# A change to a kernel

A Trainium2 kernel in raw Bass. Each change is traced through the code before it is run; then its result is given, and at the end why.

## The inputs

From the reference program:

~~~python
kernel_name = 'mk_decoder_postln_d1_seqx_r4_93de76'
~~~

The reference program's inputs, by name, type and shape:

~~~text
x: float32 [8, 256, 512]
ctx_2048: float32 [8, 256, 512]
L0_attn_Wq: float32 [512, 512]
L0_attn_Wk: float32 [512, 512]
L0_attn_Wv: float32 [512, 512]
L0_attn_Wo: float32 [512, 512]
L0_attn_Wdown: float32 [32, 32]
L0_attn_Wup: float32 [32, 32]
L0_xattn_decay: float32 [1, 16, 1]
L0_ffn_gate_cp: float32 [8134]
L0_ffn_up_cp: float32 [8134]
L0_ffn_down_cp: float32 [8134]
~~~

## The kernel

This version passes the check below. Parts that the changes do not touch are left out, as marked.

~~~python
import numpy as np
import concourse.bass as bass
from concourse import mybir
from contextlib import ExitStack
F32 = mybir.dt.float32
F32R = mybir.dt.float32r
U8 = mybir.dt.uint8
I32 = mybir.dt.int32
ALU = mybir.AluOpType
ACT = mybir.ActivationFunctionType
AX = mybir.AxisListType
P = 128
B, T, D = 8, 256, 512
H, DH = 16, 32
NTOK = B * T
TT = T // P
KT = D // P
MT = H * DH // P
HG = P // DH
INTER = 2048
EPS = 1e-5
NS = INTER * D
NC = max(16, int(NS / 128.9))
ROWS = NS // D
RT = ROWS // P
CELLS = D // P
WIN = 9
WIDE = 14
DRIFT = WIDE - WIN + 1
TGRP = 4
PAD = 8
TAPS = 6
CHUNK = 256
NCHUNK = INTER // CHUNK
JT = CHUNK // P
NB = NTOK // 512
def spline_tables():
# ... lines 38 to 41 left out
    I = (s0 * num) // den
# ... lines 43 to 46 left out
    L = I[:, 0]
# ... lines 48 to 72 left out
    U = np.zeros((P, CELLS, 2, P))
# ... lines 74 to 81 left out
TILESTEP = 4 * P * D * (NC - 1) // (NS - 1) // 4
GRPBASE = [(g * TGRP * P * D * (NC - 1)) // (NS - 1) for g in range(RT // TGRP)]
def attend(dve, sem, value):
    if not (isinstance(value, int) and value <= 0):
        dve.wait_ge(sem, value)
def build(nc, x_d, ctx_d, wq_d, wk_d, wv_d, wo_d, wdown_d, wup_d, decay_d, gate_d, up_d, down_d,
          coef_d, sel_d, u_d, mask_d, out_d):
    top = ExitStack()
    def sem(name):
        return top.enter_context(nc.semaphore(name))
    def sb(stack, name, shape, dt=F32):
        return stack.enter_context(nc.sbuf_tensor(name, shape, dt))
# ... lines 94 to 96 left out
    cps_d = nc.dram_tensor("padded_control_points", [3, PAD + NC + PAD], F32).ap()
    x2_d = nc.dram_tensor("x2", [P, NTOK // P, D], F32).ap()
    with top:
        bank = [top.enter_context(nc.psum_tensor(f"bank{i}", [P, 512], F32)) for i in range(8)]
        ident = sb(top, "ident", [P, P])
# ... lines 102 to 111 left out
        ffn(nc, sem, sb, bank, ident, half, splD, powers, mask_d, x2_d, out_v)
def setup(nc, sem, sb, bank, ident, splD, powers, half, wgt, cps_d,
          wq_d, wk_d, wv_d, wo_d, wdown_d, wup_d, gate_d, up_d, down_d, coef_d, sel_d, u_d):
    tmp = ExitStack()
# ... lines 116 to 128 left out
    dst = [sb(tmp, f"spline_coef_rows_{n}", [P, RT, P]) for n in range(3)]
# ... lines 130 to 137 left out
    with nc.Block() as block:
        def copy_coef(copy, i, eng):
            n, g = divmod(i, 4)
            src = bank[6 + i % 2][:]
            if n < 2:
                o = splD[n][:, g * 512:(g + 1) * 512]
            else:
                o = splD[n][:].rearrange("p (q o) -> p o q", q=4)[:, g * P:(g + 1) * P, :]
                src = src.rearrange("p (o q) -> p o q", q=4)
            copy(o, src).then_inc(s_dTc[i % 2], 1)
        @block.sync
        def _(sp):
            for n, (src) in enumerate((gate_d, up_d, down_d)):
                sp.dma_start(cps_d[n:n + 1, PAD:PAD + NC], src.rearrange("(a n) -> a n", a=1)).then_inc(s_pad, 16)
                for at, c in ((0, 0), (PAD + NC, NC - 1)):
                    end = bass.AP(src.tensor, c, [[0, 1], [0, PAD], [1, 1]])
                    sp.dma_start(cps_d[n:n + 1, at:at + PAD].rearrange("a (n c) -> a n c", c=1), end).then_inc(s_pad, 16)
            for n, src in zip("qk", (wq_d, wk_d)):
                sp.dma_start(raw[n][:], src.rearrange("(m p) d -> p m d", p=P)).then_inc(s_raw[n], 16)
            sp.dma_start(sel_words[:], sel_d).then_inc(s_coef, 16)
            sp.dma_start(coef[:], coef_d).then_inc(s_coef, 16)
            sp.wait_ge(s_pad, 9 * 16)
            for n in range(3):
                for g in range(RT // TGRP):
                    src = bass.AP(cps_d.tensor, n * (PAD + NC + PAD) + PAD + GRPBASE[g] - 2 - (DRIFT - 1) + 1,
                                  [[4, P], [TILESTEP, TGRP], [1, WIDE]])
                    sp.dma_start(wide[:, n, g * TGRP:(g + 1) * TGRP, :], src).then_inc(s_wide, 16)
        @block.gpsimd
        def _(pool):
            nc.gpsimd.memset(ident[:], 0.0).then_inc(s_ident0, 1)
            for i, v in enumerate((EPS, 1e-36, -0.5)):
                nc.gpsimd.memset(half[:, i, :], v)
            pool.wait_ge(s_ident0, 1)
            nc.gpsimd.affine_select(out=ident[:], in_=ident[:], compare_op=ALU.not_equal, fill=1.0,
                                    base=0, pattern=[[-1, P]], channel_multiplier=1).then_inc(s_ident, 1)
        @block.scalar
        def _(act):
            act.wait_ge(s_zero, 2)
            for src, dst_ in ((wdown_d, diag_down), (wup_d, diag_up)):
                for g in range(HG):
                    act.dma_start(dst_[g * DH:(g + 1) * DH, g * DH:(g + 1) * DH], src).then_inc(s_diag, 16)
            for n, src in zip("vo", (wv_d, wo_d)):
                act.dma_start(raw[n][:], src.rearrange("(m p) d -> p m d", p=P)).then_inc(s_raw[n], 16)
            act.dma_start(u_f[:], u_d).then_inc(s_u, 16)
            for i in range(16):
                if i >= 12:
                    act.wait_ge(s_woT, i - 11)
                    nc.scalar.copy(woT[:, i - 12, :], bank[4 + i % 2][:]).then_inc(s_woTc, 1)
            for i in range(16):
                act.wait_ge(s_fold, i + 1)
                n = "qkvo"[i // 4]
                if n == "q":
                    nc.scalar.mul(wgt[n][0][:, i % 4, :], bank[i % 4][:], float(DH) ** -0.5).then_inc(s_hi, 1)
                else:
                    nc.scalar.copy(wgt[n][0][:, i % 4, :], bank[i % 4][:]).then_inc(s_hi, 1)
            for i in range(0, 12, 2):
                act.wait_ge(s_dT, i + 1)
                copy_coef(nc.scalar.copy, i, act)
        @block.tensor
        def _(pe):
            pe.wait_ge(s_ident, 1)
            pe.wait_ge(s_raw["o"], 16)
            for m in range(MT):
                if m >= 2:
                    pe.wait_ge(s_woTc, m - 1)
                for k in range(KT):
                    last = nc.tensor.transpose(bank[4 + m % 2][:, k * P:(k + 1) * P], raw["o"][:, k, m * P:(m + 1) * P], ident[:])
                last.then_inc(s_woT, 1)
            pe.wait_ge(s_diag, 2 * HG * 16)
            for i in range(12):
                n, k = "qkv"[i // 4], i % 4
                if k == 0:
                    pe.wait_ge(s_raw[n], 16)
                if i >= 4:
                    pe.wait_ge(s_lo, i - 3)
                for m in range(MT):
                    last = nc.tensor.matmul(bank[k][:, m * P:(m + 1) * P], raw[n][:, m, k * P:(k + 1) * P],
                                            diag_down[:], start=True, stop=True)
                last.then_inc(s_fold, 1)
            pe.wait_ge(s_woTc, MT)
            pe.wait_ge(s_upT, 1)
            for m in range(MT):
                pe.wait_ge(s_lo, 12 + m - 3)
                nc.tensor.matmul(bank[m][:], diag_upT[:], woT[:, m, :], start=True, stop=True).then_inc(s_fold, 1)
            for i in range(12):
                n, g = divmod(i, 4)
                pe.wait_ge(s_dlo, n + 1)
                if i >= 2:
                    pe.wait_ge(s_dTc[i % 2], i // 2)
                for k in range(4):
                    last = nc.tensor.transpose(bank[6 + i % 2][:, k * P:(k + 1) * P], dst[n][:, 4 * g + k, :], ident[:])
                last.then_inc(s_dT, 1)
        @block.vector
        def _(dve):
            nc.vector.memset(diag_down[:], 0.0).then_inc(s_zero, 1)
            nc.vector.memset(diag_up[:], 0.0).then_inc(s_zero, 1)
            dve.wait_ge(s_diag, 2 * HG * 16)
            nc.vector.transpose(diag_upT[:], diag_up[:]).then_inc(s_upT, 1)
            dve.wait_ge(s_u, 16)
            nc.vector.tensor_copy(powers[:], u_f[:])
            for i in range(16):
                dve.wait_ge(s_hi, i + 1)
                n = "qkvo"[i // 4]
                hi, lo = wgt[n]
                nc.vector.scalar_tensor_tensor(lo[:, i % 4, :], bank[i % 4][:], float(DH) ** -0.5 if n == "q" else 1.0,
                                               hi[:, i % 4, :].bitcast(F32), ALU.mult, ALU.subtract).then_inc(s_lo, 1)
            dve.wait_ge(s_coef, 32)
            dve.wait_ge(s_wide, 12 * 16)
            for n in range(3):
                src = wide[:, n, :, :]
                nc.vector.tensor_copy(win[:, n, :, :], src[:, :, DRIFT - 1:DRIFT - 1 + WIN]).then_inc(s_win, 1)
                for d in range(1, DRIFT):
                    dve.wait_ge(s_win, n * DRIFT + d)
                    m = sel[:, d, :].rearrange("p (t o) -> p t o", o=1).to_broadcast([P, RT, WIN])
                    nc.vector.copy_predicated(win[:, n, :, :], m, src[:, :, DRIFT - 1 - d:DRIFT - 1 - d + WIN]).then_inc(s_win, 1)
            for n in range(3):
                dve.wait_ge(s_win, (n + 1) * DRIFT)
                for k in range(TAPS):
                    o = dsum[:, n, :, :] if k == 0 else dmul[:, k % 2, :, :]
                    w = win[:, n, :, k:k + CELLS].rearrange("p t (c o) -> p t c o", o=1).to_broadcast([P, RT, CELLS, 8])
                    if k >= 3:
                        dve.wait_ge(s_add, n * (TAPS - 1) + k - 2)
                    elif n:
                        dve.wait_ge(s_add, n * (TAPS - 1))
                    nc.vector.tensor_tensor(o.rearrange("p t (c e) -> p t c e", e=8),
                                            w, coef[:, k, :, :].rearrange("p t (c e) -> p t c e", e=8), ALU.mult).then_inc(s_mul, 1)
                    if k:
                        dve.wait_ge(s_mul, n * TAPS + k + 1)
                        if k > 1:
                            dve.wait_ge(s_add, n * (TAPS - 1) + k - 1)
                        nc.vector.tensor_tensor(dsum[:, n, :, :], dsum[:, n, :, :], o, ALU.add).then_inc(s_add, 1)
                dve.wait_ge(s_add, (n + 1) * (TAPS - 1))
                src = dsum[:, n, :, :].rearrange("p t (c o e) -> p (t c) o e", o=1, e=4).to_broadcast([P, RT * 8, 2, 4])
                o = dst[n][:].rearrange("p t (c r e) -> p (t c) r e", r=4, e=4)
                nc.vector.tensor_copy(o[:, :, 0:2, :].bitcast(F32R), src).then_inc(s_dhi, 1)
                dve.wait_ge(s_dhi, n + 1)
                nc.vector.tensor_tensor(o[:, :, 2:4, :].bitcast(F32R), src, o[:, :, 0:2, :], ALU.subtract).then_inc(s_dlo, 1)
            for i in range(1, 12, 2):
                dve.wait_ge(s_dT, i + 1)
                copy_coef(nc.vector.tensor_copy, i, dve)
    tmp.close()
def attention(nc, sem, sb, bank, ident, const, wgt, x_v, ctx_v, decay_d, x2_d):
    S, PJ, MI = bank[0:4], bank[4:7], bank[7]
    xin = sb("xin", [P, TT, D])
    xres = sb("xres", [P, TT, D])
    xT = sb("xT_hi", [P, KT, T], F32R), sb("xT_lo", [P, KT, T], F32R)
    stage = sb("qk_hi", [P, 2, T], F32R), sb("qk_lo", [P, 2, T], F32R)
    stack = sb("qk_stack", [P, MT, HG, 2, T], F32R)
    V = sb("V", [P, TT, D])
    probs = sb("probs", [P, HG, TT, T])
    probsT = sb("probsT", [P, HG, TT, T])
    nmax = sb("minus_max", [P, HG, TT])
    rsum = sb("row_sum", [P, TT, HG])
    rinv = sb("row_sum_inverse", [P, TT, P])
    Rb = sb("inverse_by_query", [P, T])
    y = sb("heads_out", [P, T])
    yT = sb("yT_hi", [P, MT, T], F32R), sb("yT_lo", [P, MT, T], F32R)
    cin = sb("ctx_in", [P, TT, D])
    csq = sb("ctx_squared_T", [P, KT, T])
    rsT = sb("recurrence_T", [P, KT, T])
    rs1 = sb("recurrence_plus_one", [P, TT, D])
    r1 = sb("residual", [P, TT, D])
    x2s = sb("x2_out", [P, TT, D])
    dec = sb("decay", [P, KT])
    st6 = sb("bn_stats", [P, 2, TT, 6])
    mv = sb("mean_var", [P, 2, TT, 2])
    ve = sb("var_eps", [P, 2, TT])
    rstd = sb("rstd", [P, 2, TT])
    behind = sb("behind", [P, 1])
    size, size1, scl, mu, q1, q2, keep, rkeep, e1, e2, e3 = (
        sb(n, [P, TT]) for n in "size size_one scale scaled_size q1 q2 keep rstd_kept eps1 eps2 eps3".split())
    names = ("xin xres ctx dec "
             "xt q k v s t r y ct rs o "
             "xh qh kh vc exp pta ra yh csq rs1 "
             "xl max ql kl ptv yv yl rinv scan r1 bn1 mv1 x1 t2 bn2 mv2 x2 "
             "size size1 scl ts keep rkeep "
             "ve1 rstd1 e1 e2 e3 ve2 rstd2 x2st").split()
    s = {n: sem(f"a_{n}") for n in names}
    s_stk = [sem(f"a_stack{m}") for m in range(MT)]
    NSTK = 24 * 16
    def inc(ins, name, by=1):
        ins.then_inc(s[name], by)
    def wait(eng, name, value):
        attend(eng, s[name], value)
    def pe_xt(pe, nb):
        wait(pe, "xin", 16 * nb + 16)
        for kp in range(2):
            wait(pe, "ptv", 8 * (nb - 1))
            wait(pe, "xl", 2 * nb - 2 + kp + 1)
            for k2 in range(2):
                for t in range(TT):
                    k = 2 * kp + k2
                    last = nc.tensor.transpose(S[2 + kp][:, k2 * T + t * P:k2 * T + (t + 1) * P],
                                               xin[:, t, k * P:(k + 1) * P], ident[:])
            inc(last, "xt")
    def three(pe, out, w, x, first, last):
        (wh, wl), (xh, xl) = w, x
        nc.tensor.matmul(out, wh, xh, start=first, stop=False)
        nc.tensor.matmul(out, wh, xl, start=False, stop=False)
        return nc.tensor.matmul(out, wl, xh, start=False, stop=last)
    def pe_qk(pe, nb, m):
        if m == 0:
            wait(pe, "xh", 2 * nb + 2)
            wait(pe, "xl", 2 * nb + 2)
            wait(pe, "r1", 2 * (nb - 1))
        for i, (n, low) in enumerate((("q", "ql"), ("k", "kl"))):
            wait(pe, low, 4 * nb + m)
            for k in range(KT):
                last = three(pe, PJ[i][:, 0:T], [w[:, k, m * P:(m + 1) * P] for w in wgt[n]],
                             [x[:, k, :] for x in xT], k == 0, k == KT - 1)
            inc(last, n)
    def pe_v(pe, nb):
        for t in range(TT):
            wait(pe, "ql" if t == 0 else "kl", 4 * nb + 4)
            for k in range(KT):
                last = three(pe, PJ[t][:], [x[:, k, t * P:(t + 1) * P] for x in xT],
                             [w[:, k, :] for w in wgt["v"]], k == 0, k == KT - 1)
            inc(last, "v")
    def pe_s(pe, b, m):
        pe.wait_ge(s_stk[m], NSTK * b + NSTK)
        if m == 0:
            wait(pe, "rs1", 2 * b)
            wait(pe, "xh", 2 * b + 4) if not isinstance(b, int) or b < B - 1 else None
            wait(pe, "xl", 2 * b + 4) if not isinstance(b, int) or b < B - 1 else None
        for g in range(HG):
            wait(pe, "pta" if g < 2 else "ptv", 8 * b + 2 * m)
            for t in range(TT):
                last = nc.tensor.matmul(S[g][:, t * T:(t + 1) * T], stack[:, m, g, 0, t * P:(t + 1) * P],
                                        stack[:, m, g, 1, :], start=True, stop=True)
            inc(last, "s")
    def pe_t(pe, b, m):
        for g in range(HG):
            wait(pe, "exp", 32 * b + 8 * m + 2 * g + 2)
            for kt in range(TT):
                for t in range(TT):
                    last = nc.tensor.transpose(S[g][:, kt * T + t * P:kt * T + (t + 1) * P],
                                               probs[:, g, t, kt * P:(kt + 1) * P], ident[:])
            inc(last, "t")
        wait(pe, "rinv", 4 * b + m + 1)
        wait(pe, "yv", 4 * b + m)
        for t in range(TT):
            last = nc.tensor.transpose(MI[:, T + t * P:T + (t + 1) * P], rinv[:, t, :], ident[:])
        inc(last, "r")
    def pe_pv(pe, b, m):
        wait(pe, "ra", 4 * b + m + 1)
        if m == 0:
            wait(pe, "vc", 2 * b + 2)
        for kt in range(TT):
            for g in range(HG):
                if kt == 0:
                    wait(pe, "pta" if g < 2 else "ptv", 8 * b + 2 * m + g % 2 + 1)
                h = HG * m + g
                last = nc.tensor.matmul(MI[g * DH:(g + 1) * DH, 0:T], V[:, kt, h * DH:(h + 1) * DH],
                                        probsT[:, g, kt, :], start=kt == 0, stop=kt == TT - 1)
        inc(last, "y")
    def pe_ct(pe, b, kp):
        if kp == 0:
            wait(pe, "ctx", 16 * b + 16)
        wait(pe, "csq", 2 * b + kp)
        for k2 in range(2):
            for t in range(TT):
                k = 2 * kp + k2
                last = nc.tensor.transpose(PJ[2][:, k2 * T + t * P:k2 * T + (t + 1) * P],
                                           cin[:, t, k * P:(k + 1) * P], ident[:])
        inc(last, "ct")
    def pe_rs(pe, b):
        wait(pe, "scan", 4 * b + 4)
        wait(pe, "pta", 8 * b + 8)
        for t in range(TT):
            for k in range(KT):
                last = nc.tensor.transpose(S[t][:, k * P:(k + 1) * P], rsT[:, k, t * P:(t + 1) * P], ident[:])
            inc(last, "rs")
    def pe_o(pe, b, last_batch):
        wait(pe, "yh", 4 * b + 4)
        wait(pe, "yl", 4 * b + 4)
        for t in range(TT):
            if not last_batch:
                wait(pe, "vc", 2 * b + 2 + t + 1)
            for m in range(MT):
                last = three(pe, PJ[t][:], [v[:, m, t * P:(t + 1) * P] for v in yT],
                             [w[:, m, :] for w in wgt["o"]], m == 0, m == MT - 1)
            inc(last, "o")
    def pe_batch(pe, b, proj=True, xt=True):
        for m in range(MT):
            pe_s(pe, b, m)
            if m < 2:
                pe_ct(pe, b, m)
            if proj:
                pe_qk(pe, b + 1, m)
            pe_t(pe, b, m)
            pe_pv(pe, b, m)
        pe_rs(pe, b)
        if proj:
            pe_v(pe, b + 1)
        if xt:
            pe_xt(pe, b + 2)
        pe_o(pe, b, not proj)
    def act_xh(act, nb):
        for kp in range(2):
            wait(act, "xt", 2 * nb + kp + 1)
            if kp == 0:
                wait(act, "v", 2 * nb)
            inc(nc.scalar.copy(xT[0][:, 2 * kp:2 * kp + 2, :], S[2 + kp][:].rearrange("p (k t) -> p k t", k=2)), "xh")
    def act_qkh(act, nb, m):
        for i, n in enumerate("qk"):
            wait(act, n, 4 * nb + m + 1)
            if i == 0:
                if m:
                    act.wait_ge(s_stk[m - 1], NSTK * nb + NSTK)
                else:
                    attend(act, s_stk[MT - 1], NSTK * nb)
            inc(nc.scalar.copy(stage[0][:, i, :], PJ[i][:, 0:T]), n + "h")
    def act_v(act, nb):
        for t in range(TT):
            wait(act, "v", 2 * nb + t + 1)
            wait(act, "y", 4 * nb)
            inc(nc.scalar.copy(V[:, t, :], PJ[t][:]), "vc")
    def act_exp(act, b, m):
        for g in range(HG):
            wait(act, "max", 16 * b + 4 * m + g + 1)
            for t in range(TT):
                inc(nc.scalar.activation(probs[:, g, t, :], S[g][:, t * T:(t + 1) * T], ACT.Exp,
                                         bias=nmax[:, g, t:t + 1], accum_out=rsum[:, t, g:g + 1]), "exp")
    def act_yh(act, b, m):
        wait(act, "yv", 4 * b + m + 1)
        if m == 0:
            wait(act, "o", 2 * b)
        inc(nc.scalar.copy(yT[0][:, m, :], y[:]), "yh")
    def act_batch(act, b, proj=True, xt=True):
        for m in range(MT):
            act_exp(act, b, m)
            if m:
                act_yh(act, b, m - 1)
            if m < 2:
                wait(act, "ct", 2 * b + m + 1)
                wait(act, "scan", 4 * b)
                inc(nc.scalar.activation(csq[:, 2 * m:2 * m + 2, :], PJ[2][:].rearrange("p (k t) -> p k t", k=2),
                                         ACT.Square), "csq")
            if proj:
                act_qkh(act, b + 1, m)
            for g in range(2):
                wait(act, "t", 16 * b + 4 * m + g + 1)
                inc(nc.scalar.copy(probsT[:, g, :, :], S[g][:].rearrange("p (k t) -> p k t", k=2)), "pta")
            wait(act, "r", 4 * b + m + 1)
            inc(nc.scalar.copy(Rb[:], MI[:, T:2 * T]), "ra")
        act_yh(act, b, MT - 1)
        for t in range(TT):
            wait(act, "rs", 2 * b + t + 1)
            wait(act, "t2", 2 * b)
            inc(nc.scalar.activation(rs1[:, t, :], S[t][:], ACT.Copy, bias=1.0), "rs1")
        if proj:
            act_v(act, b + 1)
        if xt:
            act_xh(act, b + 2)
    def dve_xl(dve, nb):
        for kp in range(2):
            wait(dve, "xh", 2 * nb + kp + 1)
            inc(nc.vector.tensor_tensor(xT[1][:, 2 * kp:2 * kp + 2, :], S[2 + kp][:].rearrange("p (k t) -> p k t", k=2),
                                        xT[0][:, 2 * kp:2 * kp + 2, :].bitcast(F32), ALU.subtract), "xl")
    def dve_qkl(dve, nb, m):
        for i, n in enumerate("qk"):
            wait(dve, n + "h", 4 * nb + m + 1)
            inc(nc.vector.tensor_tensor(stage[1][:, i, :], PJ[i][:, 0:T], stage[0][:, i, :].bitcast(F32),
                                        ALU.subtract), n + "l")
    def dve_y(dve, b, m):
        wait(dve, "y", 4 * b + m + 1)
        wait(dve, "ra", 4 * b + m + 1)
        wait(dve, "yl", 4 * b + m)
        inc(nc.vector.tensor_tensor(y[:], MI[:, 0:T], Rb[:], ALU.mult), "yv")
    def dve_yl(dve, b, m):
        wait(dve, "yh", 4 * b + m + 1)
        inc(nc.vector.tensor_tensor(yT[1][:, m, :], y[:], yT[0][:, m, :].bitcast(F32), ALU.subtract), "yl")
    def norm_stats(dve, b, i, ready):
        for t in range(TT):
            wait(dve, ready, 2 * b + t + 1)
            inc(nc.vector.bn_stats(st6[:, i, t, :], r1[:, t, :]), f"bn{i + 1}")
        wait(dve, f"x{i + 1}", 2 * b)
        wait(dve, f"bn{i + 1}", 2 * b + 2)
        nc.vector.memset(behind[:], 0.0)
        for t in range(TT):
            inc(nc.vector.bn_aggr(mv[:, i, t, :], st6[:, i, t, :]), f"mv{i + 1}")
    def norm_apply(dve, b, i, out, inverse):
        for t in range(TT):
            inc(nc.vector.tensor_scalar(out[:, t, :], r1[:, t, :], mv[:, i, t, 0:1], inverse[:, t:t + 1],
                                        ALU.subtract, ALU.mult), f"x{i + 1}")
    def dve_norms(dve, b, part):
        if part == 0:
            norm_stats(dve, b, 0, "r1")
        elif part == 1:
            wait(dve, "rstd1", b + 1)
            norm_apply(dve, b, 0, r1, rstd[:, 0, :])
            wait(dve, "rs1", 2 * b + 2)
            for t in range(TT):
                wait(dve, "x1", 2 * b + t + 1)
                inc(nc.vector.tensor_tensor(r1[:, t, :], r1[:, t, :], rs1[:, t, :], ALU.mult), "t2")
        elif part == 2:
            wait(dve, "t2", 2 * b + 2)
            inc(nc.vector.tensor_reduce(size[:], r1[:], AX.X, ALU.max, apply_absolute_value=True), "size")
            wait(dve, "size", b + 1)
            inc(nc.vector.tensor_scalar(size1[:], size[:], 1.0, None, ALU.max), "size1")
            wait(dve, "size1", b + 1)
            wait(dve, "e1", b)
            inc(nc.vector.reciprocal(scl[:], size1[:]), "scl")
            wait(dve, "scl", b + 1)
            for t in range(TT):
                inc(nc.vector.tensor_scalar(r1[:, t, :], r1[:, t, :], scl[:, t:t + 1], None, ALU.mult), "ts")
            norm_stats(dve, b, 1, "ts")
            inc(nc.vector.tensor_scalar(mu[:], size1[:], 2.0 ** -64, None, ALU.mult), "keep")
            wait(dve, "mv2", 2 * b + 2)
            wait(dve, "keep", 4 * b + 1)
            inc(nc.vector.tensor_tensor(q1[:], mv[:, 1, :, 1], mu[:], ALU.mult), "keep")
            wait(dve, "keep", 4 * b + 2)
            inc(nc.vector.tensor_tensor(q2[:], q1[:], mu[:], ALU.mult), "keep")
            wait(dve, "keep", 4 * b + 3)
            inc(nc.vector.tensor_scalar(keep[:], q2[:], 1.0 / D, None, ALU.is_lt), "keep")
        else:
            wait(dve, "rstd2", b + 1)
            wait(dve, "keep", 4 * b + 4)
            inc(nc.vector.tensor_tensor(rkeep[:], rstd[:, 1, :], keep[:], ALU.mult), "rkeep")
            wait(dve, "rkeep", b + 1)
            wait(dve, "x2st", 16 * b)
            norm_apply(dve, b, 1, x2s, rkeep)
    def dve_batch(dve, b, proj=True, xt=True, post=True):
        for m in range(MT):
            for g in range(HG):
                wait(dve, "s", 16 * b + 4 * m + g + 1)
                inc(nc.vector.tensor_reduce(nmax[:, g, :], S[g][:].rearrange("p (t k) -> p t k", t=TT),
                                            AX.X, ALU.max, negate=True), "max")
            if m:
                dve_y(dve, b, m - 1)
            if m:
                dve_yl(dve, b, m - 1)
            if proj:
                dve_qkl(dve, b + 1, m)
            wait(dve, "exp", 32 * b + 8 * m + 8)
            wait(dve, "r", 4 * b + m)
            src = rsum[:].rearrange("p t (g o) -> p t g o", o=1).to_broadcast([P, TT, HG, DH])
            inc(nc.vector.reciprocal(rinv[:].rearrange("p t (g o) -> p t g o", g=HG), src), "rinv")
            for g in range(2, HG):
                wait(dve, "t", 16 * b + 4 * m + g + 1)
                inc(nc.vector.tensor_copy(probsT[:, g, :, :], S[g][:].rearrange("p (k t) -> p k t", k=2)), "ptv")
            if m == 2:
                wait(dve, "csq", 2 * b + 2)
                wait(dve, "rs", 2 * b)
                for k in range(KT):
                    inc(nc.vector.tensor_tensor_scan(rsT[:, k, :], dec[:, k:k + 1].to_broadcast([P, T]),
                                                     csq[:, k, :], 0.0, ALU.mult, ALU.add), "scan")
            if post:
                dve_norms(dve, b - 1, m)
        dve_y(dve, b, MT - 1)
        dve_yl(dve, b, MT - 1)
        if xt:
            dve_xl(dve, b + 2)
        wait(dve, "xres", 16 * b + 16)
        if post:
            wait(dve, "x2", 2 * b)
        for t in range(TT):
            wait(dve, "o", 2 * b + t + 1)
            inc(nc.vector.tensor_tensor(r1[:, t, :], PJ[t][:], xres[:, t, :], ALU.add), "r1")
    def pool_rstd1(pool, b):
        wait(pool, "mv1", 2 * b + 2)
        inc(nc.gpsimd.tensor_tensor(ve[:, 0, :], mv[:, 0, :, 1], const[:, 0, :], ALU.add), "ve1")
        wait(pool, "ve1", b + 1)
        inc(nc.gpsimd.tensor_tensor(rstd[:, 0, :], ve[:, 0, :], const[:, 2, :], ALU.pow), "rstd1")
    def pool_rstd2(pool, b):
        wait(pool, "scl", b + 1)
        inc(nc.gpsimd.tensor_tensor(e1[:], scl[:], scl[:], ALU.mult), "e1")
        wait(pool, "e1", b + 1)
        inc(nc.gpsimd.tensor_tensor(e2[:], e1[:], const[:, 0, :], ALU.mult), "e2")
        wait(pool, "e2", b + 1)
        inc(nc.gpsimd.tensor_tensor(e3[:], e2[:], const[:, 1, :], ALU.add), "e3")
        wait(pool, "e3", b + 1)
        wait(pool, "mv2", 2 * b + 2)
        inc(nc.gpsimd.tensor_tensor(ve[:, 1, :], mv[:, 1, :, 1], e3[:], ALU.add), "ve2")
        wait(pool, "ve2", b + 1)
        inc(nc.gpsimd.tensor_tensor(rstd[:, 1, :], ve[:, 1, :], const[:, 2, :], ALU.pow), "rstd2")
    def sp_stack(sp, nb, m):
        wait(sp, "kl", 4 * nb + m + 1)
        hi, lo = stage
        for g in range(HG):
            src, dst = slice(g * DH, (g + 1) * DH), lambda j: slice(j * DH, (j + 1) * DH)
            for j, q, k in ((0, hi, hi), (1, lo, hi), (2, hi, lo), (3, lo, lo)):
                if q is k:
                    sp.dma_start(stack[dst(j), m, g, :, :].bitcast(F32), q[src, :, :].bitcast(F32)).then_inc(s_stk[m], 16)
                else:
                    sp.dma_start(stack[dst(j), m, g, 0, :].bitcast(F32), q[src, 0, :].bitcast(F32)).then_inc(s_stk[m], 16)
                    sp.dma_start(stack[dst(j), m, g, 1, :].bitcast(F32), k[src, 1, :].bitcast(F32)).then_inc(s_stk[m], 16)
    def at(v, b):
        return v[:, bass.ds(b, 1), :, :].rearrange("p o t d -> p (o t) d")
    def sp_batch(sp, b, proj=True):
        for m in range(MT):
            if proj:
                sp_stack(sp, b + 1, m)
    def pool_batch(pool, b, proj=True, xt=True, post=True):
        wait(pool, "r1", 2 * b)
        inc(pool.dma_start(xres[:], at(x_v, b)), "xres", 16)
        if xt:
            wait(pool, "xt", 2 * b + 4)
            inc(pool.dma_start(xin[:], at(x_v, b + 2)), "xin", 16)
        if post:
            pool_rstd1(pool, b - 1)
        if proj:
            wait(pool, "ct", 2 * b + 2)
            inc(pool.dma_start(cin[:], at(ctx_v, b + 1)), "ctx", 16)
        if post:
            pool_rstd2(pool, b - 1)
            pool_store(pool, b - 1)
    def pool_store(pool, b):
        wait(pool, "x2", 2 * b + 2)
        inc(pool.dma_start(x2_d[:, bass.ds(2 * b, 2), :], x2s[:]), "x2st", 16)
    with nc.Block() as block:
        @block.tensor
        def _(pe):
            pe_xt(pe, 0)
            for m in range(MT):
                pe_qk(pe, 0, m)
            pe_v(pe, 0)
            pe_xt(pe, 1)
            pe_batch(pe, 0)
            with pe.Fori(1, B - 2) as b:
                pe_batch(pe, b)
            pe_batch(pe, B - 2, xt=False)
            pe_batch(pe, B - 1, proj=False, xt=False)
        @block.scalar
        def _(act):
            act_xh(act, 0)
            for m in range(MT):
                act_qkh(act, 0, m)
            act_v(act, 0)
            act_xh(act, 1)
            act_batch(act, 0)
            with act.Fori(1, B - 2) as b:
                act_batch(act, b)
            act_batch(act, B - 2, xt=False)
            act_batch(act, B - 1, proj=False, xt=False)
        @block.vector
        def _(dve):
            dve_xl(dve, 0)
            for m in range(MT):
                dve_qkl(dve, 0, m)
            dve_xl(dve, 1)
            wait(dve, "dec", 4 * 16)
            dve_batch(dve, 0, post=False)
            with dve.Fori(1, B - 2) as b:
                dve_batch(dve, b)
            dve_batch(dve, B - 2, xt=False)
            dve_batch(dve, B - 1, proj=False, xt=False)
            for part in range(4):
                dve_norms(dve, B - 1, part)
        @block.gpsimd
        def _(pool):
            inc(pool.dma_start(xin[:], at(x_v, 0)), "xin", 16)
            inc(pool.dma_start(cin[:], at(ctx_v, 0)), "ctx", 16)
            wait(pool, "xt", 2)
            inc(pool.dma_start(xin[:], at(x_v, 1)), "xin", 16)
            pool_batch(pool, 0, post=False)
            with pool.Fori(1, B - 2) as b:
                pool_batch(pool, b)
            pool_batch(pool, B - 2, xt=False)
            pool_batch(pool, B - 1, proj=False, xt=False)
            pool_rstd1(pool, B - 1)
            pool_rstd2(pool, B - 1)
            pool_store(pool, B - 1)
            wait(pool, "x2st", 16 * B)
        @block.sync
        def _(sp):
            for g in range(HG):
                src = bass.AP(decay_d.tensor, g, [[0, DH], [HG, KT], [1, 1]])
                inc(sp.dma_start(dec[g * DH:(g + 1) * DH, :].rearrange("p (k o) -> p k o", o=1), src,
                                 allow_slow_non_contiguous=True), "dec", 16)
            for m in range(MT):
                sp_stack(sp, 0, m)
            sp_batch(sp, 0)
            with sp.Fori(1, B - 2) as b:
                sp_batch(sp, b)
            sp_batch(sp, B - 2)
def ffn(nc, sem, sb_, bank, ident, const, splD, powers, mask_d, x2_d, out_v):
    st = ExitStack()
    def sb(*a):
        return sb_(st, *a)
    mask_words = sb("piece_mask", [P, CELLS * ROWS // 4], I32)
    mask = mask_words[:].bitcast(U8).rearrange("p (t r) -> p t r", t=CELLS)
    acc = sb("acc", [P, NTOK // P, D])
    xT = sb("x2T_hi", [P, KT, NTOK], F32R), sb("x2T_lo", [P, KT, NTOK], F32R)
    gu = [(sb(f"gate_up_hi{i}", [P, 2, CELLS, CHUNK], F32R), sb(f"gate_up_lo{i}", [P, 2, CELLS, CHUNK], F32R)) for i in range(2)]
    dn = [(sb(f"down_hi{i}", [P, JT, D], F32R), sb(f"down_lo{i}", [P, JT, D], F32R)) for i in range(2)]
    wt = sb("weights", [P, 2, CHUNK])
# ... lines 725 to 735 left out
    G, U, Dn, WA, WB = bank[0], bank[1], bank[2:6], bank[6], bank[7]
    names = ("mask acc xt xh xl "
             "wg wd "
             "wga wda "
             "wgs wds "
             "mg md "
             "wgh wdh wgl wdl "
             "g u d silu hm hh hl add bn mv ve rstd y out").split()
    s = {n: sem(f"f_{n}") for n in names}
    def inc(ins, name, by=1):
        ins.then_inc(s[name], by)
    def wait(eng, name, value):
        attend(eng, s[name], value)
    def pe_wg(pe, c, n):
        wait(pe, "wds", NB * c + n)
        for piece, bk in ((0, WA), (1, WB)):
            for w in range(2):
                last = nc.tensor.matmul(bk[:, w * CHUNK:(w + 1) * CHUNK], powers[:, n, piece, :],
                                        splD[w][:, bass.ds(c * CHUNK, CHUNK)], start=True, stop=True)
        inc(last, "wg")
    def down_cell(u, n):
        return JT * u + n // 2, n % 2
    def pe_wd(pe, q, u, c, n):
        wait(pe, "wgs", NB * c + n + 1)
        t, hf = down_cell(u, n)
        for piece, bk in ((0, WA), (1, WB)):
            last = nc.tensor.matmul(bk[:, 0:CHUNK], powers[:, t, piece, :],
                                    splD[2][:, bass.ds(q * D + hf * CHUNK, CHUNK)], start=True, stop=True)
        inc(last, "wd")
    def act_wa(act, c, n):
        wait(act, "wg", NB * c + n + 1)
        wait(act, "wgl", NB * c + n)
        inc(nc.scalar.copy(wt[:], WA[:].rearrange("p (w i) -> p w i", w=2)), "wga")
    def act_wh(act, u, c, n):
        wait(act, "wgs", NB * c + n + 1)
        if n == 0:
            wait(act, "d", 4 * NB * (c - 1))
        inc(nc.scalar.copy(gu[u][0][:, :, n, :], wt[:]), "wgh")
    def act_wda(act, c, n):
        wait(act, "wd", NB * c + n + 1)
        wait(act, "wdl", NB * c + n)
        inc(nc.scalar.copy(wd[:], WA[:, 0:CHUNK]), "wda")
    def act_wdh(act, u, c, n):
        wait(act, "wds", NB * c + n + 1)
        _, hf = down_cell(u, n)
        inc(nc.scalar.copy(dn[u][0][:, n // 2, hf * CHUNK:(hf + 1) * CHUNK], wd[:]), "wdh")
    def dve_ws(dve, c, n):
        wait(dve, "mg", NB * c + n + 1)
        wait(dve, "wga", NB * c + n + 1)
        nc.vector.memset(behind[:], 0.0)
        m = mgu[:].rearrange("p (o i) -> p o i", o=1).to_broadcast([P, 2, CHUNK])
        inc(nc.vector.copy_predicated(wt[:], m, WB[:].rearrange("p (w i) -> p w i", w=2)), "wgs")
    def dve_wds(dve, c, n):
        wait(dve, "md", NB * c + n + 1)
        wait(dve, "wda", NB * c + n + 1)
        nc.vector.memset(behind[:], 0.0)
        inc(nc.vector.copy_predicated(wd[:], mdn[:], WB[:, 0:CHUNK]), "wds")
    def pool_masks(pool, q, u, c, n):
        wait(pool, "wgs", NB * c + n)
        inc(nc.gpsimd.tensor_copy(mgu[:], mask[:, n, bass.ds(c * CHUNK, CHUNK)]), "mg")
        wait(pool, "wds", NB * c + n)
        t, hf = down_cell(u, n)
        m = mask[:, t, :].rearrange("p (o q) -> p q o", q=4)[:, bass.ds(q, 1), hf * CHUNK:(hf + 1) * CHUNK]
        inc(nc.gpsimd.tensor_copy(mdn[:], m.rearrange("p q o -> p (q o)")), "md")
    def pool_wl(pool, u, c, n):
        wait(pool, "wgh", NB * c + n + 1)
        inc(nc.gpsimd.tensor_tensor(gu[u][1][:, :, n, :], wt[:], gu[u][0][:, :, n, :].bitcast(F32), ALU.subtract), "wgl")
        _, hf = down_cell(u, n)
        o = slice(hf * CHUNK, (hf + 1) * CHUNK)
        wait(pool, "wdh", NB * c + n + 1)
        inc(nc.gpsimd.tensor_tensor(dn[u][1][:, n // 2, o], wd[:], dn[u][0][:, n // 2, o].bitcast(F32), ALU.subtract), "wdl")
    def make_first(eng, step):
        for n in range(NB):
            step(eng, n)
    def three(out, w, x, first, last):
        (wh, wl), (xh, xl) = w, x
        nc.tensor.matmul(out, wh, xh, start=first, stop=False)
        nc.tensor.matmul(out, wh, xl, start=False, stop=False)
        return nc.tensor.matmul(out, wl, xh, start=False, stop=last)
    def pe_step(pe, u, c, n, q_next, more):
# ... lines 816 to 818 left out
        for j in range(JT):
            for w, (bk, name) in enumerate(((G, "g"), (U, "u"))):
                wait(pe, "silu" if w == 0 else "hm", JT * i + j)
                for k in range(KT):
                    last = three(bk[:], [v[:, w, k, j * P:(j + 1) * P] for v in gu[u]],
# ... lines 824 to 868 left out
    def dve_norm(dve, n):
        for t in range(4):
            wait(dve, "add", 4 * (NB * (NCHUNK - 1) + n) + t + 1)
            inc(nc.vector.bn_stats(st6[:, t, :], acc[:, 4 * n + t, :]), "bn")
        for t in range(4):
            wait(dve, "bn", 4 * n + t + 1)
            wait(dve, "y", 4 * n)
            inc(nc.vector.bn_aggr(mv[:, t, :], st6[:, t, :]), "mv")
        wait(dve, "rstd", n + 1)
        for t in range(4):
            o = acc[:, 4 * n + t, :]
            inc(nc.vector.tensor_scalar(o, o, mv[:, t, 0:1], rstd[:, t:t + 1], ALU.subtract, ALU.mult), "y")
    with nc.Block() as block:
        @block.sync
        def _(sp):
            for n in range(NB):
                inc(sp.dma_start(acc[:, 4 * n:4 * n + 4, :], x2_d[:, 4 * n:4 * n + 4, :]), "acc", 16)
            for n in range(NB):
                for t in range(4):
                    wait(sp, "y", 4 * n + t + 1)
                    inc(sp.dma_start(out_v[:, 4 * n + t, :], acc[:, 4 * n + t, :]), "out", 16)
            wait(sp, "out", 16 * 4 * NB)
        @block.tensor
        def _(pe):
            for t in range(NTOK // P):
                if t % 4 == 0:
                    wait(pe, "acc", 16 * NB)
                if t >= 4:
                    wait(pe, "xl", t - 3)
                for k in range(KT):
                    last = nc.tensor.transpose(bank[t % 4][:, k * P:(k + 1) * P], acc[:, t, k * P:(k + 1) * P], ident[:])
                inc(last, "xt")
            for n in range(NB):
                pe_wg(pe, 0, n)
                pe_wd(pe, 0, 0, 0, n)
            wait(pe, "xh", NTOK // P)
            wait(pe, "xl", NTOK // P)
            with pe.Fori(0, NCHUNK // 2 - 1) as cc:
                for u in range(2):
                    for n in range(NB):
                        pe_step(pe, u, 2 * cc + u, n, cc + u, True)
            for u in range(2):
                for n in range(NB):
                    pe_step(pe, u, NCHUNK - 2 + u, n, NCHUNK // 2 - 1, u == 0)
        @block.scalar
        def _(act):
            inc(act.dma_start(mask_words[:], mask_d), "mask", 16)
            for t in range(NTOK // P):
                wait(act, "xt", t + 1)
                inc(nc.scalar.copy(xT[0][:, :, t * P:(t + 1) * P], bank[t % 4][:].rearrange("p (k t) -> p k t", k=KT)), "xh")
            for n in range(NB):
                act_wa(act, 0, n)
                act_wh(act, 0, 0, n)
                act_wda(act, 0, n)
                act_wdh(act, 0, 0, n)
            with act.Fori(0, NCHUNK // 2 - 1) as cc:
                for u in range(2):
                    for n in range(NB):
                        act_step(act, u, 2 * cc + u, n, True)
            for u in range(2):
                for n in range(NB):
                    act_step(act, u, NCHUNK - 2 + u, n, u == 0)
        @block.vector
        def _(dve):
            for t in range(NTOK // P):
                wait(dve, "xh", t + 1)
                inc(nc.vector.tensor_tensor(xT[1][:, :, t * P:(t + 1) * P], bank[t % 4][:].rearrange("p (k t) -> p k t", k=KT),
                                            xT[0][:, :, t * P:(t + 1) * P].bitcast(F32), ALU.subtract), "xl")
            for n in range(NB):
                dve_ws(dve, 0, n)
                dve_wds(dve, 0, n)
            with dve.Fori(0, NCHUNK // 2 - 1) as cc:
                for u in range(2):
                    for n in range(NB):
                        dve_step(dve, u, 2 * cc + u, n, cc + u, True)
            for u in range(2):
                for n in range(NB):
                    dve_step(dve, u, NCHUNK - 2 + u, n, NCHUNK // 2 - 1, u == 0)
                    if u:
                        dve_norm(dve, n)
        @block.gpsimd
        def _(pool):
            wait(pool, "mask", 16)
            for n in range(NB):
                pool_masks(pool, 0, 0, 0, n)
                pool_wl(pool, 0, 0, n)
            with pool.Fori(0, NCHUNK // 2 - 1) as cc:
                for u in range(2):
                    for n in range(NB):
                        pool_masks(pool, cc + u, 1 - u, 2 * cc + u + 1, n)
                        pool_wl(pool, 1 - u, 2 * cc + u + 1, n)
            for n in range(NB):
                pool_masks(pool, NCHUNK // 2 - 1, 1, NCHUNK - 1, n)
                pool_wl(pool, 1, NCHUNK - 1, n)
            for n in range(NB):
                wait(pool, "mv", 4 * n + 4)
                inc(nc.gpsimd.tensor_tensor(ve[:], mv[:, :, 1], const[:, 0, :], ALU.add), "ve")
                wait(pool, "ve", n + 1)
                inc(nc.gpsimd.tensor_tensor(rstd[:], ve[:], const[:, 2, :], ALU.pow), "rstd")
    st.close()
_INS = ["x", "ctx_2048", "L0_attn_Wq", "L0_attn_Wk", "L0_attn_Wv", "L0_attn_Wo", "L0_attn_Wdown",
        "L0_attn_Wup", "L0_xattn_decay", "L0_ffn_gate_cp", "L0_ffn_up_cp", "L0_ffn_down_cp"]
def kernel(**inputs):
    import concourse.bacc as _bacc
    from concourse.bass_utils import run_bass_kernel_spmd as _run
    nc = _bacc.Bacc("TRN2", target_bir_lowering=False, num_devices=1)
    arrays = {f"in_{n}": np.ascontiguousarray(inputs[n]) for n in _INS}
    for name, table in zip(("coef", "sel", "powers", "mask"), spline_tables()):
        arrays[f"const_{name}"] = np.ascontiguousarray(table)
    args = [nc.dram_tensor(n, a.shape, mybir.dt.from_np(a.dtype), kind="ExternalInput").ap() for n, a in arrays.items()]
    args.append(nc.dram_tensor("out_x", (B, T, D), F32, kind="ExternalOutput").ap())
    build(nc, *args)
    r = _run(nc, [arrays], core_ids=[0])
    return r.results[0]["out_x"]
~~~

## The check

Each version is built for the chip and then run in the instruction-level simulator with its race detector on. The run must end, and the outputs must be finite and agree with the reference within bounds. A version can fail by a data race, a semaphore race, a deadlock, NaN or inf, wrong values, a read of memory that it has not written, or a refusal by the build. The simulator fills memory that was never written with NaN and refuses most reads of bytes that still belong to an earlier tile.

## Change 1, to the kernel above

~~~diff
--- before.py
+++ after.py
@@ -281,14 +281,15 @@
     xin = sb("xin", [P, TT, D])
     xres = sb("xres", [P, TT, D])
     xT = sb("xT_hi", [P, KT, T], F32R), sb("xT_lo", [P, KT, T], F32R)
-    stage = sb("qk_hi", [P, 2, T], F32R), sb("qk_lo", [P, 2, T], F32R)
-    stack = sb("qk_stack", [P, MT, HG, 2, T], F32R)
+    stage = sb("qk_parts", [P, 4, 2, T], F32R)
+    stack = sb("qk_stack", [3 * DH, MT // 2, HG, 2, 2, T], F32R)
     V = sb("V", [P, TT, D])
     probs = sb("probs", [P, HG, TT, T])
     probsT = sb("probsT", [P, HG, TT, T])
     nmax = sb("minus_max", [P, HG, TT])
     rsum = sb("row_sum", [P, TT, HG])
-    rinv = sb("row_sum_inverse", [P, TT, P])
+    rinv = sb("row_sum_inverse", [P, TT, HG])
+    rwide = sb("row_sum_inverse_wide", [P, TT, P])
     Rb = sb("inverse_by_query", [P, T])
     y = sb("heads_out", [P, T])
     yT = sb("yT_hi", [P, MT, T], F32R), sb("yT_lo", [P, MT, T], F32R)
@@ -304,17 +305,18 @@
     ve = sb("var_eps", [P, 2, TT])
     rstd = sb("rstd", [P, 2, TT])
     behind = sb("behind", [P, 1])
+    ones = sb("ones", [P, TT, HG, DH])
     size, size1, scl, mu, q1, q2, keep, rkeep, e1, e2, e3 = (
         sb(n, [P, TT]) for n in "size size_one scale scaled_size q1 q2 keep rstd_kept eps1 eps2 eps3".split())
     names = ("xin xres ctx dec "
              "xt q k v s t r y ct rs o "
              "xh qh kh vc exp pta ra yh csq rs1 "
-             "xl max ql kl ptv yv yl rinv scan r1 bn1 mv1 x1 t2 bn2 mv2 x2 "
+             "xl max ql kl ptv yv yl rinv rwide scan r1 bn1 mv1 x1 t2 bn2 mv2 x2 "
              "size size1 scl ts keep rkeep "
-             "ve1 rstd1 e1 e2 e3 ve2 rstd2 x2st").split()
+             "ones ve1 rstd1 e1 e2 e3 ve2 rstd2 x2st").split()
     s = {n: sem(f"a_{n}") for n in names}
-    s_stk = [sem(f"a_stack{m}") for m in range(MT)]
-    NSTK = 24 * 16
+    s_stk = [sem(f"a_stack{i}") for i in range(MT // 2)]
+    NSTK = 3 * HG * 16
     def inc(ins, name, by=1):
         ins.then_inc(s[name], by)
     def wait(eng, name, value):
@@ -354,7 +356,8 @@
                              [w[:, k, :] for w in wgt["v"]], k == 0, k == KT - 1)
             inc(last, "v")
     def pe_s(pe, b, m):
-        pe.wait_ge(s_stk[m], NSTK * b + NSTK)
+        if m % 2 == 0:
+            pe.wait_ge(s_stk[m // 2], NSTK * b + NSTK)
         if m == 0:
             wait(pe, "rs1", 2 * b)
             wait(pe, "xh", 2 * b + 4) if not isinstance(b, int) or b < B - 1 else None
@@ -362,8 +365,8 @@
         for g in range(HG):
             wait(pe, "pta" if g < 2 else "ptv", 8 * b + 2 * m)
             for t in range(TT):
-                last = nc.tensor.matmul(S[g][:, t * T:(t + 1) * T], stack[:, m, g, 0, t * P:(t + 1) * P],
-                                        stack[:, m, g, 1, :], start=True, stop=True)
+                last = nc.tensor.matmul(S[g][:, t * T:(t + 1) * T], stack[:, m // 2, g, 0, m % 2, t * P:(t + 1) * P],
+                                        stack[:, m // 2, g, 1, m % 2, :], start=True, stop=True)
             inc(last, "s")
     def pe_t(pe, b, m):
         for g in range(HG):
@@ -373,10 +376,10 @@
                     last = nc.tensor.transpose(S[g][:, kt * T + t * P:kt * T + (t + 1) * P],
                                                probs[:, g, t, kt * P:(kt + 1) * P], ident[:])
             inc(last, "t")
-        wait(pe, "rinv", 4 * b + m + 1)
+        wait(pe, "rwide", 4 * b + m + 1)
         wait(pe, "yv", 4 * b + m)
         for t in range(TT):
-            last = nc.tensor.transpose(MI[:, T + t * P:T + (t + 1) * P], rinv[:, t, :], ident[:])
+            last = nc.tensor.transpose(MI[:, T + t * P:T + (t + 1) * P], rwide[:, t, :], ident[:])
         inc(last, "r")
     def pe_pv(pe, b, m):
         wait(pe, "ra", 4 * b + m + 1)
@@ -441,12 +444,11 @@
     def act_qkh(act, nb, m):
         for i, n in enumerate("qk"):
             wait(act, n, 4 * nb + m + 1)
-            if i == 0:
-                if m:
-                    act.wait_ge(s_stk[m - 1], NSTK * nb + NSTK)
-                else:
-                    attend(act, s_stk[MT - 1], NSTK * nb)
-            inc(nc.scalar.copy(stage[0][:, i, :], PJ[i][:, 0:T]), n + "h")
+            if i == 0 and m == 0:
+                attend(act, s_stk[1], NSTK * nb)
+            elif i == 0 and m == 2:
+                act.wait_ge(s_stk[0], NSTK * nb + NSTK)
+            inc(nc.scalar.copy(stage[:, 2 * i, m % 2, :], PJ[i][:, 0:T]), n + "h")
     def act_v(act, nb):
         for t in range(TT):
             wait(act, "v", 2 * nb + t + 1)
@@ -497,7 +499,7 @@
     def dve_qkl(dve, nb, m):
         for i, n in enumerate("qk"):
             wait(dve, n + "h", 4 * nb + m + 1)
-            inc(nc.vector.tensor_tensor(stage[1][:, i, :], PJ[i][:, 0:T], stage[0][:, i, :].bitcast(F32),
+            inc(nc.vector.tensor_tensor(stage[:, 2 * i + 1, m % 2, :], PJ[i][:, 0:T], stage[:, 2 * i, m % 2, :].bitcast(F32),
                                         ALU.subtract), n + "l")
     def dve_y(dve, b, m):
         wait(dve, "y", 4 * b + m + 1)
@@ -570,9 +572,8 @@
             if proj:
                 dve_qkl(dve, b + 1, m)
             wait(dve, "exp", 32 * b + 8 * m + 8)
-            wait(dve, "r", 4 * b + m)
-            src = rsum[:].rearrange("p t (g o) -> p t g o", o=1).to_broadcast([P, TT, HG, DH])
-            inc(nc.vector.reciprocal(rinv[:].rearrange("p t (g o) -> p t g o", g=HG), src), "rinv")
+            wait(dve, "rwide", 4 * b + m)
+            inc(nc.vector.reciprocal(rinv[:], rsum[:]), "rinv")
             for g in range(2, HG):
                 wait(dve, "t", 16 * b + 4 * m + g + 1)
                 inc(nc.vector.tensor_copy(probsT[:, g, :, :], S[g][:].rearrange("p (k t) -> p k t", k=2)), "ptv")
@@ -613,34 +614,39 @@
         inc(nc.gpsimd.tensor_tensor(rstd[:, 1, :], ve[:, 1, :], const[:, 2, :], ALU.pow), "rstd2")
     def sp_stack(sp, nb, m):
         wait(sp, "kl", 4 * nb + m + 1)
-        hi, lo = stage
         for g in range(HG):
-            src, dst = slice(g * DH, (g + 1) * DH), lambda j: slice(j * DH, (j + 1) * DH)
-            for j, q, k in ((0, hi, hi), (1, lo, hi), (2, hi, lo), (3, lo, lo)):
-                if q is k:
-                    sp.dma_start(stack[dst(j), m, g, :, :].bitcast(F32), q[src, :, :].bitcast(F32)).then_inc(s_stk[m], 16)
-                else:
-                    sp.dma_start(stack[dst(j), m, g, 0, :].bitcast(F32), q[src, 0, :].bitcast(F32)).then_inc(s_stk[m], 16)
-                    sp.dma_start(stack[dst(j), m, g, 1, :].bitcast(F32), k[src, 1, :].bitcast(F32)).then_inc(s_stk[m], 16)
+            for j, (q, k) in enumerate(((0, 2), (1, 2), (0, 3))):
+                sp.dma_start(stack[j * DH:(j + 1) * DH, m // 2, g, :, :, :].bitcast(F32),
+                             stage[g * DH:(g + 1) * DH, q:k + 1:k - q, :, :].bitcast(F32)).then_inc(s_stk[m // 2], 16)
     def at(v, b):
         return v[:, bass.ds(b, 1), :, :].rearrange("p o t d -> p (o t) d")
     def sp_batch(sp, b, proj=True):
-        for m in range(MT):
-            if proj:
-                sp_stack(sp, b + 1, m)
+        if proj:
+            sp_stack(sp, b + 1, 1)
+            sp_stack(sp, b + 1, 3)
+    def pool_rwide(pool, b, m):
+        wait(pool, "r", 4 * b + m)
+        wait(pool, "rinv", 4 * b + m + 1)
+        src = rinv[:].rearrange("p t (g o) -> p t g o", o=1).to_broadcast([P, TT, HG, DH])
+        inc(nc.gpsimd.tensor_tensor(rwide[:].rearrange("p t (g o) -> p t g o", g=HG), src, ones[:], ALU.mult), "rwide")
     def pool_batch(pool, b, proj=True, xt=True, post=True):
         wait(pool, "r1", 2 * b)
         inc(pool.dma_start(xres[:], at(x_v, b)), "xres", 16)
         if xt:
             wait(pool, "xt", 2 * b + 4)
             inc(pool.dma_start(xin[:], at(x_v, b + 2)), "xin", 16)
+        pool_rwide(pool, b, 0)
         if post:
             pool_rstd1(pool, b - 1)
+        pool_rwide(pool, b, 1)
         if proj:
             wait(pool, "ct", 2 * b + 2)
             inc(pool.dma_start(cin[:], at(ctx_v, b + 1)), "ctx", 16)
+        pool_rwide(pool, b, 2)
         if post:
             pool_rstd2(pool, b - 1)
+        pool_rwide(pool, b, 3)
+        if post:
             pool_store(pool, b - 1)
     def pool_store(pool, b):
         wait(pool, "x2", 2 * b + 2)
@@ -687,6 +693,8 @@
         @block.gpsimd
         def _(pool):
             inc(pool.dma_start(xin[:], at(x_v, 0)), "xin", 16)
+            inc(nc.gpsimd.memset(ones[:], 1.0), "ones")
+            wait(pool, "ones", 1)
             inc(pool.dma_start(cin[:], at(ctx_v, 0)), "ctx", 16)
             wait(pool, "xt", 2)
             inc(pool.dma_start(xin[:], at(x_v, 1)), "xin", 16)
@@ -705,8 +713,8 @@
                 src = bass.AP(decay_d.tensor, g, [[0, DH], [HG, KT], [1, 1]])
                 inc(sp.dma_start(dec[g * DH:(g + 1) * DH, :].rearrange("p (k o) -> p k o", o=1), src,
                                  allow_slow_non_contiguous=True), "dec", 16)
-            for m in range(MT):
-                sp_stack(sp, 0, m)
+            sp_stack(sp, 0, 1)
+            sp_stack(sp, 0, 3)
             sp_batch(sp, 0)
             with sp.Fori(1, B - 2) as b:
                 sp_batch(sp, b)
~~~

### Trace

1. Hunks in order.
- `stage` becomes one tile `[P, 4, 2, T]`. `stack` becomes `[96, 2, HG, 2, 2, T]`. `rinv` shrinks to `[P, TT, HG]`, and `rwide [P, TT, P]` is new.
- `ones [P, TT, HG, DH]` and the semaphores `rwide` and `ones` are new. `s_stk` has 2 entries, and `NSTK = 3*HG*16 = 192`.
- `pe_s` waits on `s_stk` only at even m and indexes `m // 2`, `m % 2`.
- `pe_t` waits `rwide` and transposes `rwide`.
- `act_qkh` waits on `s_stk` at m=0 and m=2 only and writes `stage[:, 2*i, m%2, :]`.
- `dve_qkl` writes slot `2*i+1`.
- The DVE reciprocal is now `[P, TT, HG]` and waits `rwide`.
- `sp_stack` issues 12 DMAs per pair and is called with m=1 and m=3.
- `pool_rwide` is new, with four calls per batch. `ones` is memset on Pool.

2. Does the increment count match `NSTK`? One `sp_stack` call runs g=0..3 times j=0..2, so 12 DMAs × 16 = 192. m=1 goes to `s_stk[0]` and m=3 to `s_stk[1]`. The prologue gives 192 on each, and `sp_batch(0..B-2)` gives 7 more rounds, ending at 1536. The last `pe_s(7, 0)` asks 192*7+192 = 1536. The counts agree.

3. Do the slices carry the right parts? Slots are 0 = q hi, 1 = q lo, 2 = k hi, 3 = k lo. The pair (0,2) gives `0:3:2`, slots 0 and 2. (1,2) gives `1:3:1`, slots 1 and 2. (0,3) gives `0:4:3`, slots 0 and 3. Each source is [32, 2, 2, 256], and so is `stack[j*32:(j+1)*32, m//2, g, :, :, :]`. The rows hold hi·hi, lo·hi and hi·lo in q-side 0 and k-side 1, as `pe_s` reads them. All 96 partitions are written before use, and the matmul contracts exactly 96 rows starting at partition 0. The source reaches its partitions through dim 0 alone.

4. Does losing lo·lo matter? `three` already forms wh·xh, wh·xl and wl·xh for every projection, without the low product. The dropped term is the product of two rounding remainders, the smallest of the four. It is not a plausible source of wrong values.

5. Can ACT overwrite `stage` while a DMA reads it? At nb=1, m=0 ACT waits `s_stk[1]` ≥ 192, so pair 1 of nb=0 has landed. m=1 writes slot 1, whose last reader was that same pair. Before m=2, ACT waits `s_stk[0]` ≥ 384, which is pair 0 of nb=1, the last reader of both slots. m=3 follows on the same queue. DVE's low parts wait `qh`/`kh`, incremented by the ACT copies behind those waits. At nb=0, m=0 the value 0 is skipped by `attend`, and nothing has read `stage` yet. Closed.

6. Is everything written when SP issues? m=1 waits `kl` ≥ 4nb+2. That increment comes from DVE after both high copies were waited for, and after DVE's earlier low writes for m=0 and m=1 on its strict FIFO queue. m=3 waits 4nb+4 likewise. All eight parts of the pair are written under the names that the DMA reads.

7. Can a stack DMA overwrite rows still being read by PE? Pair 0 of b+1 needs `kl` from `pe_qk(b+1, 1)`, issued after `pe_s(b, 0)` and `pe_s(b, 1)`. Pair 1 needs `pe_qk(b+1, 3)`, after `pe_s(b, 2)` and `pe_s(b, 3)`. The Trainium skill's TensorE page states that matmuls start and complete in program order, so those reads are done.
`pe_s(b, 1)` and `pe_s(b, 3)` have no `s_stk` wait of their own, but the even m just before waited for both halves of the pair.

8. Could increments of two rounds meet one wait on `s_stk`? The Trainium skill's DMA page warns that overlapping DMAs on one semaphore can satisfy a wait for the earlier one. Round nb+1 of pair 0 begins only after `kl` of nb+1. That follows PE's wait at `pe_s(nb, 0)` for the full 192*(nb+1), and ACT's wait at m=2 of nb. For pair 1, `pe_s(nb, 2)` and ACT's m=0 wait of nb+1 both precede it. The rounds cannot overlap, and each wait asks for a complete round.

9. The `rinv`/`rwide` chain. DVE at (b, m) waits `rwide` ≥ 4b+m, so Pool's earlier read of `rinv` is finished. It also waits all exps, then reads `rsum`. Pool waits `r` ≥ 4b+m, so PE's transposes of the old `rwide` are done, and `rinv` ≥ 4b+m+1. PE waits `rwide` ≥ 4b+m+1.
Removing DVE's `r` wait leaves which protection? `rsum` is rewritten by ACT at m+1 after ACT waited `r` ≥ 4b+m+1, which implies `rwide` and therefore `rinv`. `probsT` writes are still behind `t`, after `pe_pv` of m-1 on PE. Closed.

10. Is the Pool instruction legal? It has three SBUF fp32 operands of shape [P, 2, 4, 32], with `rinv` broadcast by a zero step in the last dim. No PSUM is touched. `ones` is memset in full by Pool, followed by `wait(pool, "ones", 1)`. Multiplying by 1.0 leaves the reciprocal unchanged, and the (g o) order matches the old layout.

11. Pool is now in PE's critical chain: can it deadlock? At b=0, `xt` ≥ 4 comes from `pe_xt(1)`, before `pe_batch(0)`. `rwide(0,0)` needs rinv 1, which DVE issues after the exps. Then `rwide(0,1)` needs rinv 2 and r 1. `ct` ≥ 2 comes from `pe_ct(0,1)`, ahead of `pe_t(0,1)`. Next come `rwide` 2 and 3.
At b=3, `r1` ≥ 6 and `xt` ≥ 10 were met in batch 2. `rwide(3,0)` needs rinv 13, and DVE issues that before `dve_norms(2,0)`. `pool_rstd1(2)` needs `mv1` from part 0. DVE part 1 waits `rstd1` ≥ 3, but rinv 14 came before it, so neither holds the other. `rwide(3,2)` needs rinv 15, before part 2. `pool_rstd2(2)` needs `scl` and `mv2`, both from part 2, before m=3. `rwide(3,3)` needs rinv 16, before part 3, which waits `rstd2` already issued. `pool_store(2)` needs `x2` from part 3.
At b=7 the `xt` and `ct` waits drop out, and the tail after it is unchanged. No cycle.

12. ACT's m=2 wait: does pair 0 of b+1 depend on anything ACT does later? It needs `kl` of m=1, hence `pe_qk(b+1,1)` and ACT's m=1 copies, all earlier. PE's `pe_qk(b+1,2)` may proceed meanwhile. Closed.

13. Space, per partition. Growth: `stage` 4096→8192, `stack` 32768→32768, `rinv` 1024→32, `rwide` 1024, `ones` 1024, so 5152 bytes in all. Large attention tiles: 110592 bytes with `stage` and `stack`; `rwide`, `Rb`, `y` and `ones` add 4096. Small tiles come to about 704. That is 115392.
Tiles inferred from use: `wgt` 8 × 8192 = 65536, `splD` 3 × 8192 = 24576, `powers` 4096, `ident` 512, `half` under 100. Together that is about 210212 bytes, against about 208 KiB = 212992. It fits by roughly 2.7 KiB, though `build`'s allocations are partly left out.

14. No certain fault was found. The riskiest new access is the paired stage reuse, closed by `act.wait_ge(s_stk[0], NSTK * nb + NSTK)` at m=2. The new Pool hop is closed by the `r`, `rinv` and `rwide` waits. Remaining doubt lies in the space margin and the stepped slice at build. The forecast is a pass.

Verdict before the run: it passes the check (chance of passing: 85 in 100).

### Result

The version passed the check.

## Why change 1 passed

A near version failed with a data race:

~~~text
RaceCondition: Single-core race (core 0)
READ(ones) without proper synchronization with prior op WRITE(ones) which is Pool instruction #12, but this READ is only synchronized with Pool instructions through #10.
Prior Instruction I-3539 :  PL Memset out=[dt.float32@ones_set:[[256, 128], [1, 256]]] mode=Const constant=1065353216 
Current Instruction I-3547 :  PL TensorTensor wait:S[a_rinv]>=1 out=[dt.float32@row_sum_inverse_wide_set:[[256, 128], [1, 256]]] in=[dt.float32@row_sum_inverse_set:[[8, 128], [1, 8], [0, 32]], dt.float32@ones_set:[[256, 128], [1, 256]]] op=AluOpType.mult  update:S[a_rwide]++1
~~~

From that version to this one:

~~~diff
--- before.py
+++ after.py
@@ -314,5 +314,5 @@
              "xl max ql kl ptv yv yl rinv rwide scan r1 bn1 mv1 x1 t2 bn2 mv2 x2 "
              "size size1 scl ts keep rkeep "
-             "ve1 rstd1 e1 e2 e3 ve2 rstd2 x2st").split()
+             "ones ve1 rstd1 e1 e2 e3 ve2 rstd2 x2st").split()
     s = {n: sem(f"a_{n}") for n in names}
     s_stk = [sem(f"a_stack{i}") for i in range(MT // 2)]
@@ -694,5 +694,6 @@
         def _(pool):
             inc(pool.dma_start(xin[:], at(x_v, 0)), "xin", 16)
-            nc.gpsimd.memset(ones[:], 1.0)
+            inc(nc.gpsimd.memset(ones[:], 1.0), "ones")
+            wait(pool, "ones", 1)
             inc(pool.dma_start(cin[:], at(ctx_v, 0)), "ctx", 16)
             wait(pool, "xt", 2)
~~~

The place where this most easily breaks is `ones`: Pool writes it once with a memset, and Pool reads it in every `pool_rwide`. The passing version keeps it right with `inc(nc.gpsimd.memset(ones[:], 1.0), "ones")` and `wait(pool, "ones", 1)`. All later Pool work stands behind that wait.

The near version differed only there: a bare `nc.gpsimd.memset(ones[:], 1.0)` and no semaphore of that name. Its message names the pair outright: Memset I-3539 writes `ones`, and TensorTensor I-3547 reads it. The reader waited only on `S[a_rinv]>=1`, which orders `rinv`, not the memset. It was synchronized with Pool through #10, while the memset is Pool #12.

The deciding rule comes from the message: a read must be synchronized with the earlier write, even on the same engine. The GPSIMD page of the Trainium skill asks for a wait where a Pool instruction reads partitions that a different core wrote in the preceding one; here both instructions cover all 128 partitions, so each core reads what it wrote, and the rule rests on the message alone. What the near version does on a chip is not run.

The other new orders hold in the printed code. `act.wait_ge(s_stk[0], NSTK * nb + NSTK)` and the m=0 wait on `s_stk[1]` guard `stage`, and the `r`, `rinv` and `rwide` waits guard the Pool hop.

The trace in hindsight. The forecast was right. Step 10 decided it: it names the `ones` memset and closes it with `wait(pool, "ones", 1)`, the very line the near version lacked. Step 14 nevertheless ranked the paired `stage` reuse as riskiest; that access was soundly closed in step 5.

The recounts agree: 12 DMAs × 16 = 192, 8 rounds reach 1536, and growth is 5152 bytes.

Step 13 rested on tile sizes inferred for left-out allocations in `build`. The pass settles that the tiles fit and that the stepped `stage` slice is accepted by the build. It also settles, for the check, that dropping lo·lo stays within the bounds, which step 4 had argued without a number.

To carry over. When a change adds a constant tile that GPSIMD fills and a later GPSIMD instruction reads, check that a wait that covers the fill, an explicit drain or a barrier stands on GPSIMD between the fill and the read. A wait on the read's other operand, where another engine produces it, does not order the fill, unless that producer had waited, directly or through other engines, for the fill or for later GPSIMD compute.
